# A change to a kernel

A Trainium2 kernel in raw Bass. Each change is traced through the code before it is run; then its result is given, and at the end why.

## The inputs

From the reference program:

~~~python
kernel_name = 'mk_adaln_attn_ffn_d1_seqx_r8_23c13e'
~~~

The reference program's inputs, by name, type and shape:

~~~text
x: float32 [32, 32, 256]
cond_2048: float32 [32, 256]
L0_cond_ada_w: float32 [256, 1536]
L0_cond_ada_b: float32 [1536]
L0_cond_qkv_w: float32 [256, 6144]
L0_cond_qkv_b: float32 [6144]
L0_cond_out_w: float32 [2048, 256]
L0_cond_out_b: float32 [256]
L0_cond_ffn_w1: float32 [256, 1024]
L0_cond_ffn_b1: float32 [1024]
L0_cond_ffn_w2: float32 [1024, 256]
L0_cond_ffn_b2: float32 [256]
L0_attn_Wz: float32 [256, 256]
L0_attn_bz: float32 [256]
L0_attn_Wn: float32 [256, 256]
L0_attn_bn: float32 [256]
L0_cond2_coupling: float32 [256, 256]
L0_cond2_bias: float32 [256]
L0_ffn_Wr: float32 [16, 256]
L0_ffn_br: float32 [16]
L0_ffn_W1: float32 [1024, 256]
L0_ffn_W2: float32 [256, 1024]
~~~

## The kernel

This version passes the check below. Parts that the changes do not touch are left out, as marked.

~~~python
from contextlib import ExitStack
import concourse.bass as bass
from concourse import mybir
ALU = mybir.AluOpType
ACT = mybir.ActivationFunctionType
F32 = mybir.dt.float32
F16 = mybir.dt.float16
BF16 = mybir.dt.bfloat16
AX_X = mybir.AxisListType.X
P = 128
B, T, D = 32, 32, 256
N = B * T
KB = D // P
H, DH = 16, 128
QUAD = 4
NQUAD = H // QUAD
HALF = N // 2
NH = N // HALF
G = N // P
NB4 = P // T
MLP = 4 * D
MB = MLP // P
NBLK, TOPK = 16, 4
LN_EPS = 1e-6
SCALE = float(DH) ** -0.5
DT, EPSILON, ALPHA, BETA, CLAMP = 0.01, 0.08, 0.7, 0.8, 20.0
# ... lines 27 to 32 stand in the diff
                  ("bz", KB), ("bn", KB), ("c2_b", KB)):
    VEC[_name] = (_at, _at + _n)
    _at += _n
NVEC = _at
SHIFT1, SCALE1, GATE1, SHIFT2, SCALE2, GATE2 = range(6)
NBANK = 5
# ... lines 39 to 43 left out
CSCALE = 64.0
SPLIT_ORDER = [("qk", 0), ("v", 0), ("v", 1), ("qk", 1), ("qk", 2), ("o", 0), ("o", 1), ("qk", 3)]
WSCALE = 16.0
def build(nc, xT, condT, ada_w, vecs, br, wqk, wv, wo, ffn_w1, ffn_w2, wzT, wnT, coupT, wrT, w1T, w2T, out):
    with ExitStack() as ctx:
        def sb(name, shape, dt=F32):
            return ctx.enter_context(nc.sbuf_tensor(name, shape, dt))
        def sem(name):
            return ctx.enter_context(nc.semaphore(name))
        bank = [ctx.enter_context(nc.psum_tensor(f"bank{i}", [P, 512], F32)) for i in range(NBANK)]
        score = ctx.enter_context(nc.psum_tensor("score", [P, 2, 512], F32))
        spare = ctx.enter_context(nc.psum_tensor("spare", [P, 512], F32))
        x_sb = sb("x_sb", [P, KB, N])
        cond_sb = sb("cond_sb", [P, KB, B])
        adaw_sb = sb("adaw_sb", [P, KB, 6 * D])
# ... lines 59 to 64 left out
        f2_sb = sb("f2_sb", [P, MB, D])
# ... lines 66 to 70 left out
        wr_sb = sb("wr_sb", [P, KB, NBLK])
        w1_sb = sb("w1_sb", [P, KB, MLP])
        w2_sb = sb("w2_sb", [P, MB, D])
# ... lines 74 to 77 left out
        square = sb("square", [P, KB, HALF])
# ... lines 79 to 113 left out
        nneg = square[:, 0]
        tn = sb("tn", [P, HALF])
        npos = sb("npos", [P, HALF])
        za = sb("za", [P, HALF])
# ... lines 118 to 123 stand in the diff
        gelu_of = (npos[:], za[:])
# ... lines 125 to 132 stand in the diff
        q_group = centred[:, 0, 0:KB * P].rearrange("p (k n) -> p k n", k=KB)
        th16 = sb("th16", [P, KB * B], F16)
        th32 = sb("th32", [P, KB * B])
        thlo = sb("thlo", [P, KB * B], F16)
# ... lines 137 to 154 stand in the diff
        mask = sb("mask", [P, G, NBLK], BF16)
        maskx = ao_sb[:].rearrange("p j n -> p (j n)").bitcast(BF16).rearrange("p (g n) -> p g n", g=G)
        osb = x1
        def v_(name, j=None):
            a, b = VEC[name]
            return vec[:, a:b] if j is None else vec[:, a + j:a + j + 1]
# ... lines 161 to 163 left out
        qk_loaded = [sem(f"qk_loaded{j}") for j in range(QUAD)]
# ... lines 165 to 177 left out
        act_step = sem("act_step")
# ... lines 179 to 189 left out
        ptx_ready = sem("ptx_ready")
# ... lines 191 to 199 left out
        mlp_split = sem("mlp_split")
        hid_high_ready = sem("hid_high_ready")
        hid_low_ready = sem("hid_low_ready")
        coup_ready = sem("coup_ready")
# ... lines 204 to 221 stand in the diff
        act_mask_ready = sem("act_mask_ready")
        maskb_ready = sem("maskb_ready")
# ... lines 224 to 226 left out
        gelu_ready = sem("gelu_ready")
# ... lines 228 to 230 left out
        AFTER = NQUAD * USES_PER_PASS
        USE_F1 = [AFTER, AFTER + MB + KB]
        USE_GRU = [AFTER + 2 * MB + KB, AFTER + 2 * (MB + KB) + 2 * KB]
# ... lines 234 to 242 stand in the diff
            return start * (USES_PER_PASS // NBANK) + use // NBANK + 1
        NPAR = USES_PER_PASS // NBANK
        NSPLIT = len(SPLIT_ORDER)
        def split_arrays(kind, part):
            if kind == "qk":
                return wqk_sb[:, part].rearrange("p k w d -> p (k w d)"), wqk_pair[:, part % 2]
            if kind == "v":
                return wv_sb[:, part], wv_pair[:, :, part]
            o = slice(part * QUAD // 2, (part + 1) * QUAD // 2)
            return wo_sb[:, o].rearrange("p j n -> p (j n)"), wo_pair[:, :, o].rearrange("p c j n -> p c (j n)")
        def mlp_arrays(t):
# ... lines 254 to 261 stand in the diff
                self.eng, self.sem, self.n, self.base = eng, semaphore, 0, 0
            def step(self, ins):
                ins.then_inc(self.sem, 1)
                self.n += 1
            def wait(self):
                self.eng.wait_ge(self.sem, self.base + self.n)
        def runs(groups):
            out_runs, first = [], 0
            for n in range(1, len(groups) + 1):
                if n == len(groups) or groups[n] != groups[n - 1] + 1:
                    out_runs.append((groups[first], groups[n - 1] + 1))
                    first = n
# ... lines 274 to 285 left out
        def _(sp):
# ... lines 287 to 293 left out
            for dst, src in ((br_sb, br), (f1_sb, ffn_w1), (f2_sb, ffn_w2), (wz_sb, wzT), (wn_sb, wnT),
                             (coup_sb, coupT), (wr_sb, wrT), (w1_sb, w1T), (w2_sb, w2T)):
                sp.dma_start(dst[:], src).then_inc(late_loaded, 16)
            with sp.Fori(0, NQUAD - 1) as i:
                for t, (kind, part) in enumerate(SPLIT_ORDER):
# ... lines 299 to 301 left out
                    if kind == "qk":
                        sp.dma_start(wqk_sb[:, part],
                                     wqk[bass.ds(i * QUAD + QUAD + part, 1)].rearrange("a p k w d -> (a p) k w d")
                                     ).then_inc(qk_loaded[part], 16)
# ... lines 306 to 308 left out
                    else:
                        sp.dma_start(wo_sb[:], wo[:, bass.ds(i * QUAD + QUAD, QUAD)]).then_inc(o_loaded, 16)
# ... lines 311 to 319 left out
        def _(pool):
# ... lines 321 to 323 left out
            own.wait()
            nc.gpsimd.affine_select(out=ident[:], in_=ident[:], compare_op=ALU.not_equal, fill=1.0, base=0,
# ... lines 326 to 335 stand in the diff
                    kind, part = SPLIT_ORDER[t]
                    loaded = {"qk": qk_loaded[part % QUAD], "v": v_loaded, "o": o_loaded}[kind]
                    w, _ = split_arrays(kind, part)
                    pool.wait_ge(loaded, i * 16 + 16)
                    nc.gpsimd.tensor_tensor(w, w, wscale[:], ALU.mult).then_inc(scaled_ready, 1)
                def split(t):
                    w, pair = split_arrays(*SPLIT_ORDER[t])
                    pool.wait_ge(w_high_ready, i * NSPLIT + t + 1)
                    nc.gpsimd.tensor_tensor(pair[:, 1], w, pair[:, 0], ALU.subtract).then_inc(split_ready, 1)
                def place_low(j):
                    for q in range(NB4):
                        s = slice(q * T, (q + 1) * T)
                        pool.wait_ge(high_placed, i * (QUAD * NB4) + NB4 * j + q + 1)
                        nc.gpsimd.tensor_tensor(ptx[s, 1, :, s], pt[s], ptx[s, 0, :, s], ALU.subtract
                                                ).then_inc(ptx_ready, 1)
                scale(0)
                for t in range(NSPLIT):
# ... lines 353 to 355 left out
                    if t == 3:
                        pool.wait_ge(split_ready, i * NSPLIT + t + 1)
                        place_low(0)
                        pool.wait_ge(ptx_ready, i * (QUAD * NB4) + NB4)
                pool.wait_ge(split_ready, i * NSPLIT + NSPLIT)
                for j in range(1, QUAD):
# ... lines 362 to 368 stand in the diff
                for t in parts:
# ... lines 370 to 405 stand in the diff
            act.dma_start(cond_sb[:], condT).then_inc(small_loaded, 16)
            act.dma_start(adaw_sb[:], ada_w).then_inc(small_loaded, 16)
# ... lines 408 to 419 left out
            def roots(n):
                nc.scalar.activation(rstd[:, n % NH], rstd[:, n % NH], ACT.Exp, scale=-0.5).then_inc(rstd_ready, 1)
            def x1_high(n):
                h = n % NH
                for k in range(KB):
                    s = slice(h * HALF, (h + 1) * HALF)
                    act.wait_ge(normed, n * KB + k + 1)
                    nc.scalar.activation(x1_pair[:, 0, k, s], drive[:, k, s], ACT.Copy).then_inc(x1_high_ready, 1)
# ... lines 428 to 432 left out
            own.wait()
# ... lines 434 to 438 left out
            with act.Fori(0, NQUAD) as i:
                def high(use, dst, bias=None):
                    act.wait_ge(full[bank_of(use)], i * NPAR + count_of(use))
                    src = bank[bank_of(use)][:]
# ... lines 443 to 519 left out
            def mlp_high(t):
                w, high_part, _ = mlp_arrays(t)
                act.wait_ge(mlp_scaled, t + 1)
                nc.scalar.activation(high_part, w, ACT.Copy).then_inc(mlp_high_ready, 1)
# ... lines 524 to 528 left out
            for h in range(NH):
                logs(NH + h)
                own.wait()
# ... lines 532 to 535 left out
            for h in range(NH):
                for m in range(MB):
# ... lines 538 to 542 left out
                    use = USE_F1[h] + m
                    empty(use, gelu_of[n % 2], ACT.Gelu, bias=v_("ffn_b1", m), scale=1.0 / WSCALE)
# ... lines 545 to 560 stand in the diff
                    use = USE_GRU[h] + 2 * ob
                    if n >= 2:
                        act.wait_ge(z_used, n - 1)
                    empty(use, tz_of[n % 2], ACT.Tanh, bias=hb[:, ob:ob + 1], scale=0.5)
                    empty(use + 1, nn_of[n % 2], ACT.Identity, bias=v_("bn", ob))
                    if n:
                        drive_bias(n - 1)
                    act.wait_ge(gate_in, n + 1)
# ... lines 569 to 599 stand in the diff
            last_gelu(0)
            for h, (places, groups) in enumerate(LAST):
                for m in range(MB):
                    n = h * MB + m
                    act.wait_ge(masked, n + 1)
                    nc.scalar.activation(masked_pair[:, places, m, 0], gelu_of[n % 2].rearrange("p (g n) -> p g n", n=P),
                                         ACT.Copy).then_inc(masked_high_ready, 1)
                    if n == 2:
                        last_gelu(1)
                    if n in ACT_EXPANDS_LATE:
                        nc.scalar.activation(*mask_of(ACT_EXPANDS_LATE[n]), ACT.Copy).then_inc(act_mask_ready, 1)
        @block.tensor
        def _(pe):
            def mm(dst, lhsT, rhs, start, stop, **kw):
                return nc.tensor.matmul(dst, lhsT, rhs, start=start, stop=stop, **kw)
            def parts3(dst, a, b):
                return sum3(dst, ((a, b),))
            def sum3(dst, operands, start=True, stop=True):
                for n, (a, b) in enumerate(operands):
                    mm(dst, a[:, 0], b[:, 0], start and n == 0, False)
                    mm(dst, a[:, 0], b[:, 1], False, False)
                    last = mm(dst, a[:, 1], b[:, 0], False, stop and n == len(operands) - 1)
                return last
            def mean_of(src, n):
                h = n % NH
                for k in range(KB):
                    last = mm(score[:, h], ones[:], src[:, k, h * HALF:(h + 1) * HALF], k == 0, k == KB - 1)
                last.then_inc(mean_ready, 1)
            def var_of(n):
                for k in range(KB):
                    pe.wait_ge(square_ready, n * KB + k + 1)
                    last = mm(var_bank(n), ones[:], square_of[n % NH][k], k == 0, k == KB - 1)
# ... lines 632 to 639 left out
            for c in range(6 * KB):
                for k in range(KB):
                    last = mm(bank[0][:, c * B:(c + 1) * B], adaw_sb[:, k, c * P:(c + 1) * P], cond_sb[:, k],
# ... lines 643 to 645 left out
            with pe.Fori(0, NQUAD) as i:
                def fill(use):
# ... lines 648 to 660 left out
                def scores(j):
# ... lines 662 to 665 left out
                    for g in range(G):
                        q, k = (qk_sb[:, j % 2, w, :, g * P:(g + 1) * P] for w in range(2))
                        last = parts3(score[:, g // 4, (g % 4) * P:(g % 4 + 1) * P], q, k)
# ... lines 669 to 729 left out
            def fill(use):
                pe.wait_ge(free[bank_of(use)], count_of(use))
                return bank[bank_of(use)]
            def product(use, weights, rhs, nk):
                dst = fill(use)
                for k in range(nk):
                    last = mm(dst[:], weights(k), rhs(k), k == 0, k == nk - 1)
# ... lines 737 to 743 left out
            def hidden_layer(h):
                pe.wait_ge(x1_ready, NH + h + 1)
                if h == 0:
                    pe.wait_ge(mlp_split, 4)
# ... lines 748 to 752 left out
            def output_layer(h):
                if h == 0:
                    pe.wait_ge(mlp_split, 8)
                dst = [fill(USE_F2[h] + ob) for ob in range(KB)]
                for m in range(MB):
                    pe.wait_ge(hid_low_ready, h * MB + m + 1)
                    for ob in range(KB):
                        s = slice(m * D + ob * P, m * D + (ob + 1) * P)
                        hi, lo = (hid_pair[:, m, c, h * HALF:(h + 1) * HALF] for c in range(2))
                        mm(dst[ob][:], f2_parts[0][:, s], hi, m == 0, False)
                        mm(dst[ob][:], f2_parts[0][:, s], lo, False, False)
                        last = mm(dst[ob][:], f2_parts[1][:, s], hi, False, m == MB - 1)
                        if m == MB - 1:
                            last.then_inc(full[bank_of(USE_F2[h] + ob)], 1)
            def gates(h):
                pe.wait_ge(x3_ready, (h + 1) * KB)
                for ob in range(KB):
                    for w, weights in enumerate((wz_sb, wn_sb)):
                        product(USE_GRU[h] + 2 * ob + w, lambda k: weights[:, k, ob * P:(ob + 1) * P],
                                lambda k: acc[:, k, h * HALF:(h + 1) * HALF], KB)
            hidden_layer(0)
            output_layer(0)
            hidden_layer(1)
# ... lines 776 to 795 stand in the diff
                        for part in parts:
# ... lines 797 to 817 stand in the diff
                places, groups = LAST[h]
                if n == 0:
# ... lines 820 to 824 left out
                for g in range(len(groups)):
                    last = mm(mask_bank(n)[:, g * P:(g + 1) * P], maskx[:, places.start + g, m * P:(m + 1) * P],
                              ident[:], True, True)
                last.then_inc(maskb_ready, 1)
# ... lines 829 to 831 left out
            for h, (places, groups) in enumerate(LAST):
                dst = [fill(USE_G2[h] + ob) for ob in range(KB)]
                for k in range(MB):
                    pe.wait_ge(h_ready, h * MB + k + 1)
                    for ob in range(KB):
                        s = slice(k * D + ob * P, k * D + (ob + 1) * P)
                        hi, lo = (masked_pair[:, places, k, c] for c in range(2))
                        mm(dst[ob][:], w2_pair[:, 0, s], hi, k == 0, False)
                        mm(dst[ob][:], w2_pair[:, 0, s], lo, False, False)
                        last = mm(dst[ob][:], w2_pair[:, 1, s], hi, False, k == MB - 1)
                        if k == MB - 1:
                            last.then_inc(full[bank_of(USE_G2[h] + ob)], 1)
# ... lines 844 to 847 left out
        def _(dve):
# ... lines 849 to 854 left out
            def mod(c, k, h):
                nb = HALF // T
# ... lines 857 to 877 left out
            def modulate(n, shift, scale, dst, apart=False):
# ... lines 879 to 884 left out
                for k in range(KB):
                    last = V.tensor_tensor(tok(dst[:, k, s]), tok(dst[:, k, s]), mod(shift, k, h), ALU.add)
# ... lines 887 to 925 left out
                def low(use, hi, lo, bias=None):
                    pairs[0] += 1
                    dve.wait_ge(high_ready, i * PAIRS + pairs[0])
                    if bias is None:
                        ins = V.tensor_tensor(lo, bank[bank_of(use)][:], hi, ALU.subtract)
                    else:
                        ins = V.scalar_tensor_tensor(lo, bank[bank_of(use)][:], bias, hi, ALU.add, ALU.subtract)
                    ins.then_inc(free[bank_of(use)], 1)
# ... lines 934 to 1014 left out
            def hidden_lows(h):
                for m in range(MB):
                    n = h * MB + m
                    hi, lo = (hid_pair[:, m, c, h * HALF:(h + 1) * HALF] for c in range(2))
# ... lines 1019 to 1022 left out
            def residual(h):
                s = slice(h * HALF, (h + 1) * HALF)
                for ob in range(KB):
# ... lines 1026 to 1031 left out
                    V.tensor_tensor(acc[:, ob, s], acc[:, ob, s], tmp, ALU.add).then_inc(x3_ready, 1)
            def min_gru(h):
                s = slice(h * HALF, (h + 1) * HALF)
                for ob in range(KB):
# ... lines 1036 to 1049 left out
                    own.wait()
                    own.step(V.scalar_tensor_tensor(npos[:], tn[:], 0.5, npos[:], ALU.mult, ALU.add))
                    own.wait()
                    own.step(V.tensor_tensor(zb, zb, npos[:], ALU.mult))
                    own.wait()
                    a0, b0 = tok(za[:])[:, :, 0:1], tok(zb)[:, :, 0:1]
                    own.step(V.scalar_tensor_tensor(b0, a0, 0.5, b0, ALU.mult, ALU.add))
                    own.wait()
                    own.step(V.memset(a0, 0.0))
                    own.wait()
                    own.step(V.tensor_tensor_scan(npos[:], za[:], zb, 0.0, ALU.mult, ALU.add))
# ... lines 1061 to 1068 stand in the diff
            own.step(V.tensor_scalar(coup_rest[:], coup_sb[:], CSCALE, None, ALU.mult))
            own.wait()
            own.step(V.tensor_copy(coup_parts[0][:], coup_rest[:]))
            own.wait()
            own.step(V.tensor_tensor(coup_parts[1][:], coup_rest[:], coup_parts[0][:], ALU.subtract))
            own.wait()
            V.tensor_scalar(hb[:], v_("bz"), 0.5, None, ALU.mult).then_inc(coup_ready, 1)
            bias2 = sq[:].rearrange("p (k b) -> p k b", k=KB)
            own.step(V.tensor_tensor(bias2, ada[:, GATE2], v_("ffn_b2").unsqueeze(2).broadcast_to([P, KB, B]), ALU.mult))
            own.wait()
            for k in range(KB):
                own.step(V.tensor_tensor(tok(acc[:, k]), tok(acc[:, k]),
                                         bias2[:, k].unsqueeze(2).broadcast_to([P, B, T]), ALU.add))
            own.wait()
            residual(0)
            hidden_lows(1)
            dve.wait_ge(hid_low_ready, NH * MB)
            min_gru(0)
# ... lines 1087 to 1101 stand in the diff
                    own.step(ins)
                    return own.n
# ... lines 1104 to 1172 stand in the diff
            own.wait()
            for g in range(G):
                own.step(V.max(top8[:, g], lg[:, g]))
            own.wait()
            for g in range(G):
                own.step(V.match_replace(lgr[:, g], top8[:, g], lg[:, g], -BIG))
            own.wait()
            V.tensor_scalar(mask[:], lgr[:, :, 0:NBLK], -BIG, None, ALU.is_equal).then_inc(chosen, 1)
# ... lines 1181 to 1183 left out
            for h, (places, groups) in enumerate(LAST):
                if G - 1 in groups:
                    dve.wait_ge(gelu_ready, 2)
                def low_part(m):
                    n = h * MB + m
                    dve.wait_ge(masked_high_ready, n + 1)
                    V.tensor_tensor(masked_pair[:, places, m, 1], gelu_of[n % 2].rearrange("p (g n) -> p g n", n=P),
                                    masked_pair[:, places, m, 0], ALU.subtract).then_inc(h_ready, 1)
# ... lines 1192 to 1201 left out
            for h, (places, groups) in enumerate(LAST):
                for ob in range(KB):
                    use = USE_G2[h] + ob
                    wait_full(use)
                    at = 0
# ... lines 1207 to 1213 left out
def kernel(**inputs):
# ... lines 1215 to 1218 left out
    def rows(w, *shape):
# ... lines 1220 to 1251 left out
~~~

## The check

Each version is built for the chip and then run in the instruction-level simulator with its race detector on. The run must end, and the outputs must be finite and agree with the reference within bounds. A version can fail by a data race, a semaphore race, a deadlock, NaN or inf, wrong values, a read of memory that it has not written, or a refusal by the build. The simulator fills memory that was never written with NaN and refuses most reads of bytes that still belong to an earlier tile. The race detector takes semaphore waits and drains, with what follows from them, as order. Queue order serves between TensorE's matmuls and transposes, except in the row-tile case below; on another engine it does not order a compute instruction's write after an earlier compute instruction's read, whatever the distance. It also counts as data races, when nothing orders them, two engines on one PSUM bank and 32-partition quadrant, reads included; two matmuls from different row tiles of one tiling mode into one bank and quadrant; and two Pool instructions in which different Q7 cores both read or both write the same 16 partitions, the cores being counted from each operand's start partition. A wait on an engine's compute instruction covers its earlier compute instructions. Most reads of SBUF or PSUM bytes last written under another tensor's name are refused, padding included.

## Change 1, to the kernel above

~~~diff
--- before.py
+++ after.py
@@ -27,6 +27,17 @@
 UNROLL = 4
 STAGE_H = (0.5 * DT, 0.5 * DT, DT, DT / 6.0)
 BIG = 3.0e38
+PSHIFT = ALPHA / BETA
+def recovery_rows():
+    rows = [[1.0, 0.0, 0.0, 0.0, 0.0]]
+    def slope(s):
+        row = [-EPSILON * BETA * c for c in rows[s]]
+        row[s + 1] += EPSILON
+        return row
+    for s in range(3):
+        rows.append([a + STAGE_H[s] * b for a, b in zip(rows[0], slope(s))])
+    rows.append([(-a + b + 2.0 * c + d) / 3.0 + STAGE_H[3] * e for a, b, c, d, e in zip(*rows, slope(3))])
+    return rows
 VEC = {}
 _at = 0
 for _name, _n in (("ada_b", 12), ("q_b", H), ("k_b", H), ("v_b", H), ("out_b", KB), ("ffn_b1", MB), ("ffn_b2", KB),
@@ -118,6 +129,7 @@
         zb = square[:, 1]
         f1_pair = wqk_sb[:].rearrange("p j k w d -> p (j k w d)").bitcast(F16).rearrange("p (c n) -> p c n", c=2)
         f2_parts = (wv_sb[:].rearrange("p k n -> p (k n)").bitcast(F16), wo_sb[:].rearrange("p j n -> p (j n)").bitcast(F16))
+        w1_pair = f2_sb[:].rearrange("p m n -> p (m n)").bitcast(F16).rearrange("p (c n) -> p c n", c=2)
         w2_pair = f1_sb[:].rearrange("p k n -> p (k n)").bitcast(F16).rearrange("p (c n) -> p c n", c=2)
         masked_pair = big[:, :].bitcast(F16).rearrange("p (s m c n) -> p s m c n", s=G, m=MB, c=2)
         hid_pair = big[:, :].bitcast(F16).rearrange("p (m c n) -> p m c n", m=MB, c=2)
@@ -125,8 +137,12 @@
         centred_of = ((centred[:, 0], centred[:, 1]), (nn_[:], tn[:]))
         square_of = ((square[:, 0], square[:, 1]), (npos[:], za[:]))
         drive = sb("drive", [P, KB, N])
-        dbias = sb("dbias", [P, T, KB * B])
-        qp = sb("qp", [P, 4, 2 * KB * B])
+        drive_pair = sb("drive_pair", [P, 2, T, KB * B], F16)
+        c2_shifted = sb("c2_shifted", [P, KB])
+        scaled_eye = sb("scaled_eye", [P, P], F16)
+        qs = sb("qs", [P, 4, KB * B])
+        ps = sb("ps", [P, KB * B])
+        pscaled = sb("pscaled", [P, 5, KB * B])
         padded = adaw_sb[:].rearrange("p k n -> p (k n)")[:, 0:KB * (T + UNROLL) * B].rearrange(
             "p (k t b) -> p k t b", k=KB, t=T + UNROLL)
         trace = padded[:, :, UNROLL - 1:]
@@ -137,18 +153,11 @@
         sq = sb("sq", [P, KB * B])
         cub = sb("cub", [P, KB * B])
         base = sb("base", [P, KB * B])
-        qd = sb("qd", [P, 2, KB * B])
-        pc = sb("pc", [P, 3, KB * B])
-        pfac = sb("pfac", [P, 6, KB * B])
-        pterm = sb("pterm", [P, 2, KB * B])
-        bp = sb("bp", [P, KB * B])
-        lin = sb("lin", [P, 2, KB * B])
-        lin4 = sb("lin4", [P, KB * B])
-        d6 = sb("d6", [P, KB * B])
-        comb = sb("comb", [P, KB * B])
+        lin = sb("lin", [P, 3, KB * B])
         pacc = sb("pacc", [P, KB * B])
-        pend = sb("pend", [P, KB * B])
         qn = sb("qn", [P, KB * B])
+        q_high = sb("q_high", [P, KB, P], F16)
+        q_low = sb("q_low", [P, KB, P], F16)
         lg = sb("lg", [P, G, NBLK + TOPK])
         top8 = sb("top8", [P, G, 8])
         lgr = sb("lgr", [P, G, NBLK + TOPK])
@@ -204,18 +213,21 @@
         x3_ready = sem("x3_ready")
         gate_in = sem("gate_in")
         z_used = sem("z_used")
-        dbias_ready = sem("dbias_ready")
+        drive_high = sem("drive_high")
+        drive_low = sem("drive_low")
+        eye_ready = sem("eye_ready")
         tn_ready = sem("tn_ready")
         q_ready = sem("q_ready")
         clip_ready = sem("clip_ready")
-        pacc_ready = sem("pacc_ready")
+        p_scaled = sem("p_scaled")
+        q_high_ready = sem("q_high_ready")
+        q_low_ready = sem("q_low_ready")
         trace_done = sem("trace_done")
         th16_ready = sem("th16_ready")
         th32_ready = sem("th32_ready")
         lo_ready = sem("lo_ready")
         coupled = sem("coupled")
         p_ready = sem("p_ready")
-        bp_ready = sem("bp_ready")
         logits_ready = sem("logits_ready")
         chosen = sem("chosen")
         mask_ready = sem("mask_ready")
@@ -234,9 +246,10 @@
         USE_F2 = [AFTER + MB, AFTER + 2 * MB + KB + 2 * KB]
         USE_G2 = [AFTER + 2 * (MB + KB) + 2 * KB * NH + KB * h for h in range(NH)]
         LAST = [(slice(G // 2, G), list(range(G // 2 - 1, G - 1))), (slice(0, G // 2), [G - 1, *range(G // 2 - 1)])]
-        FIRST_HIDDEN = 4
-        GELU_AT = (9, 13)
-        LOGITS_AT = 14
+        HIDDEN_AT = {n: range(5 * (n - 4), 5 * (n - 3)) for n in range(4, 10)} | {
+            n: range(30 + 6 * (n - 10), 36 + 6 * (n - 10)) for n in range(10, 13)}
+        GELU_AT = (10, 14)
+        LOGITS_FROM, LOGITS_AT = 3, 6
         def bank_of(use):
             return use % NBANK
         def count_of(use, start=0):
@@ -254,8 +267,9 @@
             f, t = t // 4, t % 4
             s = slice(t * 512, (t + 1) * 512)
             w = (f1_sb[:].rearrange("p k n -> p (k n)"), f2_sb[:].rearrange("p m n -> p (m n)"),
-                 w2_sb[:].rearrange("p m n -> p (m n)"))[f][:, s]
-            hi, lo = ((f1_pair[:, 0], f1_pair[:, 1]), f2_parts, (w2_pair[:, 0], w2_pair[:, 1]))[f]
+                 w2_sb[:].rearrange("p m n -> p (m n)"), w1_sb[:].rearrange("p k n -> p (k n)"))[f][:, s]
+            hi, lo = ((f1_pair[:, 0], f1_pair[:, 1]), f2_parts, (w2_pair[:, 0], w2_pair[:, 1]),
+                      (w1_pair[:, 0], w1_pair[:, 1]))[f]
             return w, hi[:, s], lo[:, s]
         class Own:
             def __init__(self, eng, semaphore):
@@ -326,10 +340,10 @@
                                     pattern=[[-1, P]], channel_multiplier=1).then_inc(ident_ready, 1)
             own.step(nc.gpsimd.memset(ptx[:], 0.0))
             own.step(nc.gpsimd.memset(wscale[:], WSCALE))
-            for s, f in enumerate((*(-BETA * h * EPSILON for h in STAGE_H[0:3]), 2.0,
-                                   1.0 - 3.0 * BETA * STAGE_H[3] * EPSILON, 1.0 / 3.0)):
-                own.step(nc.gpsimd.memset(pfac[:, s], f))
-            own.wait()
+            own.step(nc.gpsimd.memset(scaled_eye[:], 0.0))
+            own.wait()
+            nc.gpsimd.affine_select(out=scaled_eye[:], in_=scaled_eye[:], compare_op=ALU.not_equal, fill=CSCALE, base=0,
+                                    pattern=[[-1, P]], channel_multiplier=1).then_inc(eye_ready, 1)
             nc.gpsimd.drain().then_inc(ptx_cleared, 1)
             with pool.Fori(0, NQUAD) as i:
                 def scale(t):
@@ -362,7 +376,7 @@
                     place_low(j)
                 pool.wait_ge(ptx_ready, i * (QUAD * NB4) + QUAD * NB4)
             pool.wait_ge(late_loaded, 9 * 16)
-            for parts in (range(0, 8), range(8, 12)):
+            for parts in (range(0, 8), range(8, 16)):
                 for t in parts:
                     w, _, _ = mlp_arrays(t)
                     nc.gpsimd.tensor_tensor(w, w, wscale[:], ALU.mult).then_inc(mlp_scaled, 1)
@@ -370,36 +384,7 @@
                     w, high_part, low_part = mlp_arrays(t)
                     pool.wait_ge(mlp_high_ready, t + 1)
                     nc.gpsimd.tensor_tensor(low_part, w, high_part, ALU.subtract).then_inc(mlp_split, 1)
-            pool.wait_ge(mlp_split, 12)
-            pool.wait_ge(ptx_ready, NQUAD * QUAD * NB4)
-            start = own.n
-            gt = nc.gpsimd.tensor_tensor
-            with pool.Fori(0, T // UNROLL) as i:
-                own.n, own.base = 0, i * (11 * UNROLL) + start
-                def p_(s):
-                    return qp[:, s, KB * B:]
-                for u, s in ((u, s) for u in range(UNROLL) for s in range(4)):
-                    pool.wait_ge(p_ready, i * (4 * UNROLL) + 4 * u + s + 1)
-                    if s < 3:
-                        own.step(gt(bp[:], p_(s), pfac[:, s], ALU.mult))
-                        if s == 0:
-                            own.step(nc.gpsimd.tensor_scalar(pc[:, 0], p_(0), STAGE_H[0] * EPSILON * ALPHA, None, ALU.add))
-                        own.wait()
-                        gt(bp[:], bp[:], pc[:, s // 2], ALU.add).then_inc(bp_ready, 1)
-                    if s == 0:
-                        own.step(nc.gpsimd.tensor_scalar(pc[:, 1], p_(0), STAGE_H[2] * EPSILON * ALPHA, None, ALU.add))
-                        own.step(nc.gpsimd.tensor_scalar(pc[:, 2], p_(0), -3.0 * STAGE_H[3] * EPSILON * ALPHA, None,
-                                                         ALU.add))
-                    if s == 1:
-                        own.step(gt(pacc[:], p_(1), pc[:, 2], ALU.subtract))
-                    if s >= 2:
-                        own.step(gt(pterm[:, s - 2], p_(s), pfac[:, s + 1], ALU.mult))
-                        own.wait()
-                        own.step(gt(pacc[:], pacc[:], pterm[:, s - 2], ALU.add))
-                    if s == 3:
-                        own.wait()
-                        gt(pacc[:], pacc[:], pfac[:, 5], ALU.mult).then_inc(pacc_ready, 1)
-                assert own.n == 11 * UNROLL, own.n
+            pool.wait_ge(mlp_split, 16)
         @block.scalar
         def _(act):
             own = Own(act, act_step)
@@ -545,16 +530,16 @@
                     act.wait_ge(free[bank_of(use)], count_of(use) + 1)
                     nc.scalar.activation(hid_pair[:, m, 0, h * HALF:(h + 1) * HALF], gelu_of[n % 2], ACT.Copy
                                          ).then_inc(hid_high_ready, 1)
-            for t in range(8, 12):
+            for t in range(8, 16):
                 mlp_high(t)
             act.wait_ge(coup_ready, 1)
             def drive_bias(n):
                 h, ob = n // KB, n % KB
                 nb = B // NH
                 act.wait_ge(z_used, n + 1)
-                nc.scalar.activation(dbias[:, :, ob * B + h * nb:ob * B + (h + 1) * nb],
+                nc.scalar.activation(drive_pair[:, 0, :, ob * B + h * nb:ob * B + (h + 1) * nb],
                                      drive[:, ob, h * HALF:(h + 1) * HALF].rearrange("p (b t) -> p t b", t=T),
-                                     ACT.Identity, bias=v_("c2_b", ob)).then_inc(dbias_ready, 1)
+                                     ACT.Identity, bias=c2_shifted[:, ob:ob + 1]).then_inc(drive_high, 1)
             n = 0
             for h in range(NH):
                 for ob in range(KB):
@@ -569,31 +554,54 @@
                     nc.scalar.activation(tn[:], nneg, ACT.Tanh, scale=0.5).then_inc(tn_ready, 1)
                     n += 1
             drive_bias(n - 1)
+            ROWS = recovery_rows()
+            PSCALE = [-h * row[0] for h, row in zip(STAGE_H, ROWS)] + [ROWS[4][0]]
+            def scale_p(j):
+                nc.scalar.activation(pscaled[:, j], ps[:], ACT.Copy, scale=PSCALE[j]).then_inc(p_scaled, 1)
+            start = own.n
+            act.wait_ge(p_ready, 1)
+            scale_p(0)
+            scale_p(1)
             with act.Fori(0, T // UNROLL) as i:
                 for u, s in ((u, s) for u in range(UNROLL) for s in range(4)):
-                    act.wait_ge(q_ready, i * (4 * UNROLL) + 4 * u + s + 1)
-                    src = qp[:, s, 0:KB * B] if s else qn[:]
+                    n = 4 * u + s
+                    act.wait_ge(q_ready, i * (4 * UNROLL) + n + 1)
+                    src = qs[:, s] if s else qn[:]
                     nc.scalar.activation(th16[:], src, ACT.Tanh).then_inc(th16_ready, 1)
                     nc.scalar.activation(th32[:], src, ACT.Tanh).then_inc(th32_ready, 1)
+                    if s == 0:
+                        for j in range(2, 5):
+                            scale_p(j)
                     if s == 1:
                         nc.scalar.activation(
                             padded[:, :, bass.ds(i * UNROLL + u + UNROLL - 1, 1), :].rearrange("p k a b -> p (k a) b"),
-                            qp[:, 0, 0:KB * B].rearrange("p (k b) -> p k b", k=KB), ACT.Copy).then_inc(trace_done, 1)
-                    if (u, s) == (0, 3):
-                        nc.scalar.activation(q_group.rearrange("p k (t b) -> p k t b", b=B),
-                                             padded[:, :, bass.ds(i * UNROLL, UNROLL), :], ACT.Copy)
-                    if 4 * u + s == LOGITS_AT:
+                            qs[:, 0].rearrange("p (k b) -> p k b", k=KB), ACT.Copy).then_inc(trace_done, 1)
+                    if n == 2:
+                        act.wait_ge(trace_done, i * UNROLL + 1)
+                        own.step(nc.scalar.activation(q_group.rearrange("p k (t b) -> p k t b", b=B),
+                                                      padded[:, :, bass.ds(i * UNROLL, UNROLL), :], ACT.Copy))
+                    if n == 3:
+                        act.wait_ge(act_step, start + i + 1)
+                        nc.scalar.activation(q_high[:], q_group, ACT.Copy).then_inc(q_high_ready, 1)
+                    if s == 3:
+                        act.wait_ge(p_ready, i * UNROLL + u + 2)
+                        scale_p(0)
+                        scale_p(1)
+                    if n == LOGITS_AT:
                         nc.scalar.activation(lg[:, bass.ds(i, 1), 0:NBLK].rearrange("p a c -> p (a c)"),
-                                             score[:, 1, 0:NBLK], ACT.Copy)
-                    if 4 * u + s in GELU_AT:
-                        half = GELU_AT.index(4 * u + s)
+                                             spare[:, 0:NBLK], ACT.Copy)
+                    if n in GELU_AT:
+                        half = GELU_AT.index(n)
                         nc.scalar.activation(
                             hid_of[:, bass.ds(i, 1), half * 4:(half + 1) * 4].rearrange("p a m n -> p (a m n)"),
-                            bank[half][:], ACT.Gelu)
+                            bank[half][:], ACT.Gelu, scale=1.0 / WSCALE)
+            act.wait_ge(trace_done, T + 1)
+            nc.scalar.activation(q_high[:].rearrange("p k (t b) -> p k t b", b=B), trace[:, :, T - UNROLL + 1:],
+                                 ACT.Copy).then_inc(q_high_ready, 1)
             def last_gelu(half):
                 act.wait_ge(hidden_ready, half + 1)
                 nc.scalar.activation(hid_of[:, 0, half * 4:(half + 1) * 4].rearrange("p m n -> p (m n)"), bank[half][:],
-                                     ACT.Gelu).then_inc(gelu_ready, 1)
+                                     ACT.Gelu, scale=1.0 / WSCALE).then_inc(gelu_ready, 1)
             act.wait_ge(chosen, 1)
             for g in ACT_EXPANDS:
                 nc.scalar.activation(*mask_of(g), ACT.Copy).then_inc(act_mask_ready, 1)
@@ -776,20 +784,24 @@
             gates(0)
             output_layer(1)
             gates(1)
-            def hidden(m, q):
-                for k in range(KB):
-                    last = mm(bank[m // 4][:, m % 4 * P:(m % 4 + 1) * P], w1_sb[:, k, m * P:(m + 1) * P], q[:, k],
-                              k == 0, k == KB - 1)
-                return last
-            def logits(q):
-                for k in range(KB):
-                    last = mm(score[:, 1, 0:NBLK], q[:, k], wr_sb[:, k], k == 0, k == KB - 1)
-                return last
+            def hidden(part):
+                m, k, c = part // 6, part % 6 // 3, part % 3
+                w = w1_pair[:, c // 2, k * MLP + m * P:k * MLP + (m + 1) * P]
+                return mm(bank[m // 4][:, m % 4 * P:(m % 4 + 1) * P], w, (q_low if c == 1 else q_high)[:, k],
+                          part % 6 == 0, part % 6 == 5)
+            def logits(q, k):
+                return mm(spare[:, 0:NBLK], q[:, k], wr_sb[:, k], k == 0, k == KB - 1)
+            pe.wait_ge(mlp_split, 16)
+            pe.wait_ge(eye_ready, 1)
+            pe.wait_ge(drive_low, KB * NH)
             with pe.Fori(0, T // UNROLL) as i:
                 for n in range(4 * UNROLL):
-                    dst = score[:, 0]
+                    dst = score[:, n % 2]
+                    for c in range(2):
+                        mm(dst[:, 0:KB * B], scaled_eye[:],
+                           drive_pair[:, c, bass.ds(i * UNROLL + n // 4, 1)].rearrange("p a n -> p (a n)"), c == 0, False,
+                           skip_group_check=True)
                     pe.wait_ge(th16_ready, i * (4 * UNROLL) + n + 1)
-                    first = True
                     for parts, src, ready in ((coup_parts, th16, None), (coup_parts[0:1], thlo, lo_ready)):
                         if ready is not None:
                             pe.wait_ge(ready, i * (4 * UNROLL) + n + 1)
@@ -797,21 +809,24 @@
                             for ob in range(KB):
                                 for k in range(KB):
                                     last = mm(dst[:, ob * B:(ob + 1) * B], part[:, k, ob * P:(ob + 1) * P],
-                                              src[:, k * B:(k + 1) * B], first, False, skip_group_check=True)
-                                    first = False
+                                              src[:, k * B:(k + 1) * B], False, False, skip_group_check=True)
                     last.then_inc(coupled, 1)
-                    m = n - FIRST_HIDDEN
-                    if 0 <= m < MB:
-                        hidden(m, q_group)
-                    if m == MB:
-                        logits(q_group)
+                    if n in (LOGITS_FROM, LOGITS_FROM + 1):
+                        logits(q_group, n - LOGITS_FROM)
+                    if n in HIDDEN_AT:
+                        if n == min(HIDDEN_AT):
+                            pe.wait_ge(q_low_ready, i + 1)
+                        for part in HIDDEN_AT[n]:
+                            hidden(part)
             flat = trace.rearrange("p k t b -> p k (t b)")[:, :, B:]
             pe.wait_ge(trace_done, T + 1)
-            logits(flat[:, :, N - P:]).then_inc(logits_ready, 1)
+            logits(flat[:, :, N - P:], 0)
+            logits(flat[:, :, N - P:], 1).then_inc(logits_ready, 1)
             def last_hidden(half):
-                for m in range(4 * half, 4 * half + 4):
-                    last = hidden(m, flat[:, :, N - P:])
+                for part in range(24 * half, 24 * half + 24):
+                    last = hidden(part)
                 last.then_inc(hidden_ready, 1)
+            pe.wait_ge(q_low_ready, T // UNROLL + 1)
             last_hidden(0)
             def masks(h, m):
                 n = h * MB + m
@@ -1061,8 +1076,19 @@
                     own.wait()
                     V.tensor_tensor(drive[:, ob, s], x_sb[:, ob, s], npos[:], ALU.add).then_inc(z_used, 1)
                     dve.wait_ge(z_used, n + 1)
+                    if n:
+                        drive_lows(n - 1)
+            def drive_lows(n):
+                h, ob = n // KB, n % KB
+                at = slice(ob * B + h * (B // NH), ob * B + (h + 1) * (B // NH))
+                dve.wait_ge(drive_high, n + 1)
+                V.scalar_tensor_tensor(drive_pair[:, 1, :, at],
+                                       drive[:, ob, h * HALF:(h + 1) * HALF].rearrange("p (b t) -> p t b", t=T),
+                                       c2_shifted[:, ob:ob + 1], drive_pair[:, 0, :, at], ALU.add, ALU.subtract
+                                       ).then_inc(drive_low, 1)
             own.step(V.memset(padded[:, :, 0:UNROLL - 1], 0.0))
-            V.tensor_copy(qp[:, 0, KB * B:], cond_sb[:].rearrange("p k b -> p (k b)")).then_inc(p_ready, 1)
+            V.tensor_scalar(ps[:], cond_sb[:].rearrange("p k b -> p (k b)"), PSHIFT, None, ALU.subtract).then_inc(p_ready, 1)
+            own.step(V.tensor_scalar(c2_shifted[:], v_("c2_b"), PSHIFT, None, ALU.subtract))
             own.wait()
             hidden_lows(0)
             dve.wait_ge(late_loaded, 9 * 16)
@@ -1087,15 +1113,14 @@
             residual(1)
             min_gru(1)
             V.tensor_copy(qn[:], cond_sb[:].rearrange("p k b -> p (k b)")).then_inc(q_ready, 1)
-            dve.wait_ge(p_ready, 1)
+            drive_lows(KB * NH - 1)
             dve.wait_ge(q_ready, 1)
-            dve.wait_ge(dbias_ready, KB * NH)
             H1, H2, H6 = STAGE_H[0], STAGE_H[2], STAGE_H[3]
+            ROWS = recovery_rows()
             RK = 23
             start = own.n
             stt = V.scalar_tensor_tensor
-            w64 = KB * B
-            q_, p_ = (lambda s: qp[:, s, 0:w64]), (lambda s: qp[:, s, w64:])
+            q_ = lambda s: qs[:, s]
             with dve.Fori(0, T // UNROLL) as i:
                 own.n, own.base = 0, i * (UNROLL * RK) + start
                 def mark(ins):
@@ -1104,69 +1129,79 @@
                 def wait_for(n):
                     dve.wait_ge(dve_step, own.base + n)
                 for u in range(UNROLL):
-                    t4, t3 = i * (4 * UNROLL) + 4 * u, i * (3 * UNROLL) + 3 * u
-                    d_t = dbias[:, bass.ds(i * UNROLL + u, 1)].rearrange("p a c -> p (a c)")
-                    V.tensor_scalar(q_(0), qn[:], CLAMP, -CLAMP, ALU.min, ALU.max).then_inc(clip_ready, 1)
-                    dve.wait_ge(clip_ready, i * UNROLL + u + 1)
-                    for s in range(4):
-                        hs = STAGE_H[s]
-                        if s == 1:
-                            lined = mark(stt(lin[:, 1], p_(1), -H1, qd[:, 0], ALU.mult, ALU.add))
-                        if s == 2:
-                            wait_for(behind)
-                            lined = mark(stt(lin[:, 0], p_(2), -H2, qd[:, 1], ALU.mult, ALU.add))
-                        if s == 3:
-                            wait_for(behind)
-                            lined4 = mark(stt(lin4[:], comb[:], 1.0 / 3.0, d6[:], ALU.mult, ALU.add))
-                        if s:
-                            dve.wait_ge(q_ready, t4 + s + 1)
-                        if s == 0:
-                            lined = mark(stt(qd[:, 0], d_t, H1, q_(0), ALU.mult, ALU.add))
-                        squared = mark(V.tensor_tensor(sq[:], q_(s), q_(s), ALU.mult))
-                        if s == 0:
-                            wait_for(lined)
-                            lined = mark(stt(lin[:, 0], p_(0), -H1, qd[:, 0], ALU.mult, ALU.add))
-                        if s in (1, 2):
-                            dve.wait_ge(bp_ready, t3 + s + 1)
-                            stt(p_(s + 1), q_(s), hs * EPSILON, bp[:], ALU.mult, ALU.add).then_inc(p_ready, 1)
-                        if s == 3:
-                            wait_for(lined4)
-                            lined = mark(stt(lin[:, 1], p_(3), -H6, lin4[:], ALU.mult, ALU.add))
-                            dve.wait_ge(pacc_ready, i * UNROLL + u + 1)
-                            pended = mark(stt(pend[:], q_(3), H6 * EPSILON, pacc[:], ALU.mult, ALU.add))
+                    t4, t5 = i * (4 * UNROLL) + 4 * u, i * (5 * UNROLL) + 5 * u
+                    def square(s):
+                        return mark(V.tensor_tensor(sq[:], q_(s), q_(s), ALU.mult))
+                    def cube(s, squared, own_q):
+                        wait_for(squared)
+                        return mark(stt(cub[:], sq[:], -3.0 - 3.0 * own_q / STAGE_H[s], q_(s), ALU.add, ALU.mult))
+                    def low(s):
                         dve.wait_ge(th32_ready, t4 + s + 1)
                         V.tensor_tensor(thlo[:], th32[:], th16[:], ALU.subtract).then_inc(lo_ready, 1)
-                        wait_for(squared)
-                        cubed = mark(stt(cub[:], sq[:], -3.0 if s < 3 else -3.0 - 1.0 / hs, q_(s), ALU.add, ALU.mult))
-                        if s == 0:
-                            dve.wait_ge(bp_ready, t3 + 1)
-                            stt(p_(1), q_(0), hs * EPSILON, bp[:], ALU.mult, ALU.add).then_inc(p_ready, 1)
-                        if s == 1:
-                            differed = mark(V.tensor_tensor(comb[:], q_(1), q_(0), ALU.subtract))
-                        if s == 2:
-                            wait_for(differed)
-                            mark(stt(comb[:], q_(2), 2.0, comb[:], ALU.mult, ALU.add))
-                        if s == 3:
-                            wait_for(pended)
-                            V.tensor_scalar(p_(0), pend[:], CLAMP, -CLAMP, ALU.min, ALU.max).then_inc(p_ready, 1)
+                    def based(s, cubed, linear):
                         wait_for(cubed)
-                        based = mark(stt(base[:], cub[:], -hs / 3.0, lin[:, s % 2], ALU.mult, ALU.add))
-                        if s == 1:
-                            behind = mark(stt(qd[:, 1], d_t, H2, q_(0), ALU.mult, ALU.add))
-                        if s == 2:
-                            behind = mark(V.tensor_scalar(d6[:], d_t, H6, None, ALU.mult))
-                        dve.wait_ge(p_ready, t4 + s + 2)
-                        wait_for(based)
+                        return mark(stt(base[:], cub[:], -STAGE_H[s] / 3.0, linear, ALU.mult, ALU.add))
+                    def stage(s, n):
+                        wait_for(n)
                         dve.wait_ge(coupled, t4 + s + 1)
-                        stt(q_(s + 1) if s < 3 else qn[:], score[:, 0, 0:w64], hs / CSCALE, base[:], ALU.mult, ALU.add
-                            ).then_inc(q_ready, 1)
-                    dve.wait_ge(q_ready, t4 + 5)
+                        stt(q_(s + 1) if s < 3 else qn[:], score[:, s % 2, 0:KB * B], STAGE_H[s] / CSCALE, base[:],
+                            ALU.mult, ALU.add).then_inc(q_ready, 1)
+                        dve.wait_ge(q_ready, t4 + s + 2)
+                    clipped = mark(V.tensor_scalar(q_(0), qn[:], CLAMP, -CLAMP, ALU.min, ALU.max))
+                    wait_for(clipped)
+                    squared = square(0)
+                    dve.wait_ge(p_scaled, t5 + 2)
+                    lined2 = mark(stt(lin[:, 0], q_(0), 1.0 - H1 * ROWS[1][1], pscaled[:, 1], ALU.mult, ALU.add))
+                    cubed = cube(0, squared, 1.0)
+                    low(0)
+                    dve.wait_ge(p_scaled, t5 + 3)
+                    lined3 = mark(stt(lin[:, 1], q_(0), 1.0 - H2 * ROWS[2][1], pscaled[:, 2], ALU.mult, ALU.add))
+                    stage(0, based(0, cubed, pscaled[:, 0]))
+                    dve.wait_ge(p_scaled, t5 + 4)
+                    lined4 = mark(stt(lin[:, 2], q_(0), -1.0 / 3.0 - H6 * ROWS[3][1], pscaled[:, 3], ALU.mult, ALU.add))
+                    squared = square(1)
+                    wait_for(lined3)
+                    lined3 = mark(stt(lin[:, 1], q_(1), -H2 * ROWS[2][2], lin[:, 1], ALU.mult, ALU.add))
+                    cubed = cube(1, squared, 0.0)
+                    low(1)
+                    wait_for(lined4)
+                    lined4 = mark(stt(lin[:, 2], q_(1), 1.0 / 3.0 - H6 * ROWS[3][2], lin[:, 2], ALU.mult, ALU.add))
+                    wait_for(lined2)
+                    stage(1, based(1, cubed, lin[:, 0]))
+                    dve.wait_ge(p_scaled, t5 + 5)
+                    summed = mark(stt(pacc[:], q_(0), ROWS[4][1], pscaled[:, 4], ALU.mult, ALU.add))
+                    squared = square(2)
+                    wait_for(lined4)
+                    lined4 = mark(stt(lin[:, 2], q_(2), 2.0 / 3.0 - H6 * ROWS[3][3], lin[:, 2], ALU.mult, ALU.add))
+                    cubed = cube(2, squared, 0.0)
+                    low(2)
+                    wait_for(summed)
+                    summed = mark(stt(pacc[:], q_(1), ROWS[4][2], pacc[:], ALU.mult, ALU.add))
+                    wait_for(lined3)
+                    stage(2, based(2, cubed, lin[:, 1]))
+                    wait_for(summed)
+                    summed = mark(stt(pacc[:], q_(2), ROWS[4][3], pacc[:], ALU.mult, ALU.add))
+                    squared = square(3)
+                    wait_for(summed)
+                    summed = mark(stt(pacc[:], q_(3), ROWS[4][4], pacc[:], ALU.mult, ALU.add))
+                    cubed = cube(3, squared, 1.0 / 3.0)
+                    low(3)
+                    wait_for(summed)
+                    V.tensor_scalar(ps[:], pacc[:], CLAMP - PSHIFT, -CLAMP - PSHIFT, ALU.min, ALU.max).then_inc(p_ready, 1)
+                    wait_for(lined4)
+                    stage(3, based(3, cubed, lin[:, 2]))
+                    if u == 0:
+                        dve.wait_ge(q_high_ready, i + 1)
+                        V.tensor_tensor(q_low[:], q_group, q_high[:], ALU.subtract).then_inc(q_low_ready, 1)
                 assert own.n == RK * UNROLL, own.n
             own.n, own.base = start + T * RK, 0
             V.tensor_scalar(trace[:, :, T], qn[:].rearrange("p (k b) -> p k b", k=KB), CLAMP, -CLAMP, ALU.min,
                             ALU.max).then_inc(trace_done, 1)
+            dve.wait_ge(q_high_ready, T // UNROLL + 1)
+            V.tensor_tensor(q_low[:].rearrange("p k (t b) -> p k t b", b=B), trace[:, :, T - UNROLL + 1:],
+                            q_high[:].rearrange("p k (t b) -> p k t b", b=B), ALU.subtract).then_inc(q_low_ready, 1)
             dve.wait_ge(logits_ready, 1)
-            own.step(V.tensor_copy(lg[:, 0, 0:NBLK], score[:, 1, 0:NBLK]))
+            own.step(V.tensor_copy(lg[:, 0, 0:NBLK], spare[:, 0:NBLK]))
             own.wait()
             own.step(V.tensor_tensor(lg[:, :, 0:NBLK], lg[:, :, 0:NBLK],
                                      br_sb[:].unsqueeze(1).broadcast_to([P, G, NBLK]), ALU.add))
~~~

### Trace

**Step 1, hunks in order.**
- Constants: PSHIFT and `recovery_rows()`, five rows of coefficients over (p0, q0..q3).
- `w1_pair`: fp16 view of `f2_sb`.
- Buffers: `dbias`, `qp`, `qd`, `pc`, `pfac` and others go. `drive_pair`, `c2_shifted`, `scaled_eye`, `qs`, `ps`, `pscaled`, `q_high`, `q_low` come; `lin` has 3 slots.
- Semaphores: `drive_high`, `drive_low`, `eye_ready`, `p_scaled`, `q_high_ready`, `q_low_ready` replace three.
- Schedule: HIDDEN_AT, GELU_AT (10, 14), LOGITS_FROM 3, LOGITS_AT 6; `mlp_arrays` gains t 12..15.
- Pool: builds `scaled_eye`, splits 16 parts, loses its recovery loop.
- ACT: fp16 drive, `scale_p`, `q_group` copy at n=2, `q_high` at n=3, logits from `spare`, Gelu scaled by 1/16.
- PE: `hidden(part)`, logits into `spare`, drive through `scaled_eye`, alternating `score` banks.
- DVE: `drive_lows`, new step body, `q_low`.

**Step 2, algebra.** With p' = p - ALPHA/BETA, the slope is EPSILON*(q - BETA*p'); `slope` has exactly that. The last row is (-p0+p1+2p2+p3)/3 + H6*slope(3). This equals RK4, because p1-p0 and p2-p0 are half-step slopes and p3-p0 is a full-step one. The q equation loses PSHIFT through `c2_shifted`. The clamp becomes CLAMP-PSHIFT and -CLAMP-PSHIFT.

`cube` times -h/3 gives -h q³/3 + h q + own_q*q. For s=0, own_q=1 and the linear term is -H1*p0. For s=1, lin0 is q0(1-H1*R1[1]) plus `pscaled[1]`. For s=2, lin1 takes q0, then q1. For s=3, lin2 takes -1/3, 1/3, 2/3 and own_q=1/3. PSCALE has four negative entries and ROWS[4][0]. All of these match.

**Step 3, space.** New small buffers take 8+256+1024+256+1280+1024+768 = 4616 bytes. Those removed took 2048+512+768+1536+512+256+512+256*4 = 7168. `drive_pair` is 8192, as `dbias` was. Space shrinks.

**Step 4, w1 split into f2_sb.** Does ACT overwrite `f2_sb` while Pool reads it? `mlp_high(12)` waits `mlp_scaled` 13. Pool scales 8..15 only after the lows of 0..7, and a wait covers its earlier instructions. ACT's own reads at t=4..7 are ordered through `mlp_high_ready`, which Pool awaited. Sizes: 2048 fp32 becomes 2×2048 fp16, and w1 has 2*1024 columns. The w1 scale of 16 is removed by `scale=1.0 / WSCALE`. PE waits `mlp_split` 16.

**Step 5, Pool eye.** memset, `own.wait()`, in-place select, `eye_ready`. Every operand starts at partition 0, so each core keeps its own partitions. PE waits `eye_ready` 1.

**Step 6, drive pair.** DVE at n increments `z_used` to n+1, then `drive_lows(n-1)` waits `drive_high` n. ACT runs `drive_bias(n-1)` before `act.wait_ge(gate_in, n + 1)`, so it precedes what DVE needs from it at n; no cycle. Index 3 is done by `drive_bias(n - 1)` after the loop and `drive_lows(KB * NH - 1)`. `c2_shifted` is written before DVE's early `own.wait()`, and ACT reads it after `coup_ready`. Each slice is 16 columns by 32 steps, together 64 columns. PE waits `drive_low` 4.

**Step 7, eye matmul ahead of its wait.** It writes `score[:, n % 2]` before `th16_ready` n+1. Could DVE still read that bank for n-2? At n-1 PE waited `th16_ready` n. That tanh waited `q_ready` n, which is raised by the stage of n-2 after its PSUM read. For n=2: th16 count 2 needs `q_ready` 2, the stage of n=0. For n=0 of a later trip, n=15 gave the same wait. On the first trip `drive_low` 4 lies behind DVE's earlier reads, and through `drive_high` behind ACT's. DVE's concurrent read for n-1 is in the other bank.

The first eye matmul has start and covers all 64 columns; later ones accumulate. The clear is per bank, and the other open sums are in other banks. The result is 64*(drive+coupling), and `stage` divides by CSCALE.

**Step 8, hidden and logits.** HIDDEN_AT gives 0..29 for n=4..9 and 30..47 for n=10..12, 48 = 8*2*3. Groups run one after another. Bank 0 ends with part 23 at n=8. ACT at n=10 waits `q_ready` 11, after `coupled` of n=9, which covers it; PE is then in bank 1. Part 47 comes at n=12, and ACT at n=14 follows `coupled` of n=13.

Logits go to `spare` at n=3 and 4; ACT reads at n=6 after `coupled` of n=5. The next trip's writes follow later th16 waits. `q_group` is written at ACT n=2, and PE reads it after th16 of n=3, which is later on ACT.

**Step 9, q_high and q_low.** ACT n=2 waits `trace_done` 4i+1: increments come at n=1,5,9,13, so trip 0 has 1, trip 4 has 17, trip 7 has 29. n=3 waits `act_step` start+i+1, one step per trip. Lines 443-519, with earlier steps, are left out; no such count can be checked further.

DVE waits `q_high_ready` i+1 after u=0, and PE waits `q_low_ready` i+1 at n=4. ACT issues `q_high` before its `p_ready` wait, so there is no cycle. Rewriting `q_low` follows `coupled` of n=3, behind last trip's hidden reads. Rewriting `q_group` follows `q_ready` waits behind DVE's read. At the end both counts reach 9, and `trace[:, :, 29:]` has four steps. ACT's last `q_high` follows `trace_done` 33, hence `coupled` of n=15.

**Step 10, pscaled.** Counts: 2 at the start, +3 at s=0, +2 at s=3, so 5 per step; DVE waits t5+2..t5+5 fit (step 1: 7). `p_ready` is 1 at first; ACT waits 2 in step 0, 33 in the last. DVE raises it before stage 3, needing only `th32` of s=3, which ACT issued earlier. `ps` is rewritten after `p_scaled` t5+5, behind all its readers. `pscaled[0]` and `[1]` are rewritten at s=3, after `q_ready` shows stages 0 and 1 done; slots 2..4 only after stage 3.

**Step 11, DVE body.** Marks: clipped, squared, lined2, cubed, lined3, based (6); lined4, squared, lined3, cubed, lined4, based (12); summed, squared, lined4, cubed, summed, based (18); summed, squared, summed, cubed, based (23). RK=23 holds. Each in-place update has a `wait_for` of its producer. `cub` is rewritten after its `based` was awaited, `sq` after `wait_for(cubed)`, and `base` after the `q_ready` wait. `pacc` in the next step follows stage 3's `based`, issued after the clamp. q0 is rewritten after `th32` of s=3, behind ACT's trace copy at s=1. `thlo` follows `coupled`. Each stage reads one PSUM operand.

**Step 12, a name.** `def square(s)` makes `square` local to the DVE function, where the outer tensor has the same name. Does a printed DVE line use the tensor before? None does; they use `zb`, `npos`, `tok`. Lines 857-877 and 1036-1049 are left out, so this stays a small risk.

**Step 13, precision.** A pair of fp16 values keeps about 22 bits of drive and of q. Logits remain fp32, so the top-k choice should hold.

**Step 14, weighing.** No fault was found. The riskiest access is the eye matmul into `score[:, n % 2]` before its wait, closed by the previous turn's `pe.wait_ge(th16_ready, i * (4 * UNROLL) + n + 1)`. What remains are unseen lines and rounding. The forecast is a pass.

Verdict before the run: it passes the check (chance of passing: 87 in 100).

### Result

The version passed the check. It also gave the right result on a Trainium2 chip.

## Why change 1 passed

A near version failed with a data race:

~~~text
RaceCondition: Single-core race (core 0)
READ(adaw_sb) without proper synchronization with prior op WRITE(adaw_sb) which is Activation instruction #410, but this READ is only synchronized with Activation instructions through #409.
Prior Instruction I-749 : ACT Activation out=[dt.float32@adaw_sb_set:R[Activation_tmp_747][[3072, 128], [1152, 2], [1, 32]]] in=[dt.float32@qs_set:[[256, 128], [1, 64]], 0, 1, 0] func=ActivationFunctionType.Copy  update:S[trace_done]++1
[cut]
~~~

From that version to this one:

~~~diff
--- before.py
+++ after.py
@@ -578,4 +578,5 @@
                             qs[:, 0].rearrange("p (k b) -> p k b", k=KB), ACT.Copy).then_inc(trace_done, 1)
                     if n == 2:
+                        act.wait_ge(trace_done, i * UNROLL + 1)
                         own.step(nc.scalar.activation(q_group.rearrange("p k (t b) -> p k t b", b=B),
                                                       padded[:, :, bass.ds(i * UNROLL, UNROLL), :], ACT.Copy))
~~~

The fragile place is the `q_group` copy at `n == 2`. It reads `padded[:, :, bass.ds(i * UNROLL, UNROLL), :]`, which is slots 4i to 4i+3. Slot 4i+3 is written one stage earlier on the same engine, at `s == 1` with u = 0, through `bass.ds(i * UNROLL + u + UNROLL - 1, 1)`. That copy raises `trace_done`.

The line that keeps it right is `act.wait_ge(trace_done, i * UNROLL + 1)`. Each trip adds four increments, so this count is reached exactly by the trip's first trace copy. The two Tanh instructions at n = 2 lie between writer and reader but wait only on `q_ready`.

The near version lacks that line. Its message names I-749, a Copy from `qs` into `adaw_sb` (the tensor behind `padded`) that updates `trace_done`. The read of `adaw_sb` was ordered only through Activation instruction #409, while the write is #410. The reading instruction is cut from the message; it is likely the `q_group` copy, since the added wait stands directly before it.

The rule comes from the check and the message: the race detector takes semaphore waits and drains as order, not ScalarE's queue. The VectorE page's stale ScalarE accumulator output was measured between two consecutive ops, while here two Tanh instructions lie between, so it does not settle this pair on the chip; no run of the near version there is shown.

The trace in hindsight. The forecast was right. Step 9 decided it: it quotes the `trace_done` wait and counts 1, 17 and 29 for trips 0, 4 and 7, which recount correctly. It does not say that slot 4i+3 is the one just written, and step 14 ranked the eye matmul as riskiest instead.



Recounted: 4616 and 7168 bytes, RK 23, 48 hidden parts, final counts of 9, `p_ready` 33.

The pass settles step 12's doubt about `square` in unseen DVE lines, step 9's doubt about the left-out steps, and step 13's guess that precision suffices, for the test's inputs.

To carry over. When a ScalarE copy reads a window of slots inside a loop, find the newest slot in the window and check that a semaphore wait covers the ScalarE instruction that wrote it in the same trip.
